# Rework of the closing phase: row sums inverted per pair of banks, final scaling shared by ScalarE and VectorE, last low-half checks and first loads reordered

A Trainium2 kernel in raw Bass, reviewed for correctness before it was run.

## The reference

~~~python
import numpy as np
import jax
import jax.numpy as jnp
def _softmax(x, axis=-1):
    return jax.nn.softmax(x, axis=axis)
def _gelu(x):
    return jax.nn.gelu(x, approximate=True)
def _silu(x):
    return jax.nn.silu(x)
def _sigmoid(x):
    return jax.nn.sigmoid(x)
def _layernorm(x, axis=-1, eps=1e-05):
    m = jnp.mean(x, axis=axis, keepdims=True)
    v = jnp.var(x, axis=axis, keepdims=True)
    return (x - m) / jnp.sqrt(v + eps)
def _scatter_add(tgt, idx, src, axis=0):
    return tgt.at[idx].add(src)
def _segment_sum(src, seg, n):
    return jax.ops.segment_sum(src, seg, n)
kernel_name = 'mk_rec_standalone_d1_rec_r8_a2f685'
def setup_inputs(seed: int=0):
    np.random.seed(seed)
    _w = jnp.asarray
    def _rec_inputs():
        import jax
        import jax.numpy as jnp
        _rk = jax.random.key(seed)
        r_entity_idxs = jax.random.bernoulli(jax.random.fold_in(_rk, 1), 0.5, (1024, 12500)).astype(jnp.float32)
        return r_entity_idxs
    r_entity_idxs = _rec_inputs()
    def _L0_rec_setup():
        import jax, jax.numpy as jnp
        import numpy as np
        BATCH = 256
        N_ENTITIES = 12500
        LATENT = 128
        key = jax.random.key(seed)
        k1, k2 = jax.random.split(key)
        entity_idxs = jax.random.randint(k1, (BATCH, N_ENTITIES), 0, 2).astype(jnp.float32)
        W = jax.random.normal(k2, (LATENT, N_ENTITIES), dtype=jnp.float32) * (1.0 / np.sqrt(N_ENTITIES))
        return {'entity_idxs': entity_idxs, 'W': W}
    _L0_rec_all = _L0_rec_setup()
    _L0_rec_in = {k: v for k, v in _L0_rec_all.items() if k in ('W',)}
    del _L0_rec_all
    return {'r_entity_idxs': r_entity_idxs, 'L0_rec_W': _L0_rec_in['W']}
def reference(r_entity_idxs, L0_rec_W):
    import jax
    import jax.numpy as jnp
    def _L0_rec_ref(entity_idxs, W):
        import jax, jax.numpy as jnp
        import numpy as np
        BATCH = 256
        N_ENTITIES = 12500
        LATENT = 128
        entities = jnp.einsum('be,le->bl', entity_idxs, W)
        s = jnp.sum(entity_idxs, axis=1)
        s_safe = jnp.where(s != 0, s, 1.0)
        scale = jnp.where(s != 0, 1.0 / s_safe, 1.0)
        return entities * scale[:, None]
    y = _L0_rec_ref(r_entity_idxs, L0_rec_W)
    return y
_drawn_inputs = setup_inputs
def setup_inputs(seed=0):
    import zlib
    import numpy as np
    out = dict(_drawn_inputs(seed))
    spreads = {}
    factors = {}
    for name, (base, spread) in spreads.items():
        noise = np.random.default_rng([zlib.crc32(name.encode()), seed]).standard_normal(out[name].shape)
        drawn = base * np.exp(spread * noise) if base else spread * noise
        out[name] = jnp.asarray(drawn.astype(out[name].dtype))
    for name, factor in factors.items():
        out[name] = (out[name] * factor).astype(out[name].dtype)
    return out
~~~

## The kernel before

This version passed the check below.

~~~python
from contextlib import ExitStack
import concourse.bass as bass
from concourse import mybir
F32 = mybir.dt.float32
BF16 = mybir.dt.bfloat16
U16 = mybir.dt.uint16
I32 = mybir.dt.int32
ALU = mybir.AluOpType
ACT = mybir.ActivationFunctionType
AX = mybir.AxisListType
P = 128
T = 8
CHUNK = 2
CHUNKS = T // CHUNK
SLOTS = 2
LOW, TOP = 0, 1
PARTS = 3
PIECE = 2
def rec_kernel(nc, x_t, w_t, out):
    E, B = x_t.shape
    L = w_t.shape[1]
    BANKS = B // P
    PIECES = BANKS // PIECE
    USERS = PIECE * P
    BLOCKS = E // (P * T)
    head_rows = E - BLOCKS * P * T
    head = [(r, min(P, head_rows - r)) for r in range(0, head_rows, P)]
    HEAD = len(head)
    ONES = PARTS * L
    N = ONES + 1
    LAST_COL = BLOCKS * CHUNKS
    CHECKS = LAST_COL + 2 * (PIECES - 1) + CHUNKS
    assert BLOCKS % 2 == 0 and BLOCKS >= 4 and HEAD == 2 and N < 512 and B % USERS == 0
    x_blocks = x_t[head_rows:E, :].rearrange("(n p j) b -> n p j b", p=P, j=T)
    w_blocks = w_t[head_rows:E, :].rearrange("(n p j) l -> n p j l", p=P, j=T)
    with ExitStack() as ctx:
        def sb(name, shape, dt):
            return ctx.enter_context(nc.sbuf_tensor(name, shape, dt))
        def sem(name):
            return ctx.enter_context(nc.semaphore(name))
        x_sb = sb("x_sb", [P, SLOTS, T, B], F32)
        w_raw = sb("w_raw", [P, SLOTS, T, L], F32)
        w_rest = sb("w_rest", [P, T, L], F32)
        w_parts = sb("w_parts", [P, SLOTS, T, N], BF16)
        low_max = sb("low_max", [P, CHECKS], F32)
        act_out = sb("act_out", [P, 2, CHUNK * B], BF16)
        any_low = sb("any_low", [P, 1], BF16)
        one = sb("one", [P, 1], BF16)
        inexact = sb("inexact", [1, 1], I32)
        row_sum = sb("row_sum", [P, BANKS, 3], F32)
        y_sum = sb("y_sum", [P, BANKS, L], F32)
        y = sb("y", [P, BANKS, L], F32)
        w_full = sb("w_full", [P, SLOTS, T, L + 1], F32)
        acc = ctx.enter_context(nc.psum_tensor("acc", [P, BANKS, 512], F32))
        x_top = x_sb[:, :, :, :].bitcast(BF16).rearrange("p s j (b h) -> p s j b h", h=2)[:, :, :, :, TOP]
        x_low = x_sb[:, :, :, :].bitcast(U16).rearrange("p s j (b h) -> p s j b h", h=2)[:, :, :, :, LOW]
        w_top = w_raw[:, :, :, :].bitcast(BF16).rearrange("p s j (l h) -> p s j l h", h=2)[:, :, :, :, TOP]
        rest_top = w_rest[:, :, :].bitcast(BF16).rearrange("p j (l h) -> p j l h", h=2)[:, :, :, TOP]
        def part(s, k, rows=P, tiles=slice(0, T)):
            return w_parts[0:rows, s, tiles, k * L:(k + 1) * L]
        WHOLE = [(P, slice(0, T))]
        SHORT = [(rows, slice(k, k + 1)) for k, (_, rows) in enumerate(head)]
        def chunk(c):
            return slice(c * CHUNK, (c + 1) * CHUNK)
        def users(q):
            return slice(q * USERS, (q + 1) * USERS)
        x_in = [[sem(f"x_in_{s}_{c}") for c in range(CHUNKS)] for s in range(SLOTS)]
        w_in = [sem(f"w_in_{s}") for s in range(SLOTS)]
        x_head_in = [sem(f"x_head_in_{k}") for k in range(HEAD)]
        w_head_in = sem("w_head_in")
        piece_in = [sem(f"piece_in_{q}") for q in range(PIECES - 1)]
        ones_set = sem("ones_set")
        hi_done = sem("hi_done")
        rest_done = sem("rest_done")
        mid_done = sem("mid_done")
        split_done = sem("split_done")
        products_done = sem("products_done")
        dve_checked = sem("dve_checked")
        act_checked = sem("act_checked")
        bank_full = sem("bank_full")
        lo_out = sem("lo_out")
        mid_added = sem("mid_added")
        sum_step = sem("sum_step")
        y_summed = sem("y_summed")
        y_ready = sem("y_ready")
        y_out = sem("y_out")
        low_known = sem("low_known")
        low_summed = sem("low_summed")
        path_known = sem("path_known")
        full_in = [sem(f"full_in_{s}") for s in range(SLOTS)]
        full_used = sem("full_used")
        full_bank = sem("full_bank")
        full_step = sem("full_step")
        full_inverse = sem("full_inverse")
        full_ready = sem("full_ready")
        full_out = sem("full_out")
        block = ctx.enter_context(nc.Block())
        @block.gpsimd
        def _(pool):
            nc.gpsimd.memset(w_parts[:, :, :, ONES:N], 1.0)
            nc.gpsimd.memset(w_full[:, :, :, L:L + 1], 1.0)
            nc.gpsimd.memset(one[:, :], 1.0)
            nc.gpsimd.memset(low_max[:, :], 0.0).then_inc(ones_set, 1)
        @block.sync
        def _(sp):
            def load_w(m, s):
                sp.dma_start(w_raw[:, s, :, :].rearrange("p j l -> p (j l)"),
                             w_blocks[m - 1].rearrange("p j l -> p (j l)")).then_inc(w_in[s], 16)
            def load_x(m, s, c):
                sp.dma_start(x_sb[:, s, chunk(c), :].rearrange("p j b -> p (j b)"),
                             x_blocks[m - 1, :, chunk(c), :].rearrange("p j b -> p (j b)")).then_inc(x_in[s][c], 16)
            def free_chunk(m, c):
                sp.wait_ge(products_done, m * CHUNKS + c + 1)
                sp.wait_ge(act_checked if c % 2 else dve_checked, m * CHUNKS + c + 1)
            for k, (row, rows) in enumerate(head):
                sp.dma_start(w_raw[0:rows, 0, k, :], w_t[row:row + rows, :]).then_inc(w_head_in, 16)
            for k, (row, rows) in enumerate(head):
                sp.dma_start(x_sb[0:rows, 0, k, :], x_t[row:row + rows, :]).then_inc(x_head_in[k], 16)
            load_w(1, 1)
            load_x(1, 1, 0)
            load_x(1, 1, 1)
            sp.wait_ge(split_done, 1)
            load_w(2, 0)
            load_x(1, 1, 2)
            load_x(1, 1, 3)
            with sp.Fori(1, BLOCKS // 2) as i:
                for s in range(SLOTS):
                    m = 2 * i + s
                    sp.wait_ge(split_done, m)
                    load_w(m + 1, 1 - s)
                    for c in range(CHUNKS):
                        free_chunk(m - SLOTS, c)
                        load_x(m, s, c)
            for c in range(CHUNKS):
                free_chunk(BLOCKS - SLOTS, c)
            for q in range(PIECES - 1):
                sp.dma_start(x_sb[:, 0, :, users(q)], x_blocks[BLOCKS - 1, :, :, users(q)]).then_inc(piece_in[q], 16)
            for c in range(CHUNKS):
                sp.dma_start(x_sb[:, 0, chunk(c), users(PIECES - 1)],
                             x_blocks[BLOCKS - 1, :, chunk(c), users(PIECES - 1)]).then_inc(x_in[0][c], 16)
            for q in range(PIECES):
                sp.wait_ge(y_ready, (q + 1) * PIECE)
                sp.dma_start(out[users(q), :].rearrange("(b p) l -> p b l", p=P),
                             y[:, q * PIECE:(q + 1) * PIECE, :]).then_inc(y_out, 16)
            sp.wait_ge(path_known, 1)
            with sp.If(sp.value_load(inexact[0:1, 0:1], min_val=0, max_val=1) != 0):
                def load_full(n, s):
                    sp.dma_start(w_full[:, s, :, 0:L], w_blocks[n]).then_inc(full_in[s], 16)
                    sp.dma_start(x_sb[:, s, :, :], x_blocks[n]).then_inc(full_in[s], 16)
                load_full(0, 0)
                load_full(1, 1)
                with sp.Fori(1, BLOCKS // 2) as i:
                    for s in range(SLOTS):
                        sp.wait_ge(full_used, 2 * i + s - 1)
                        load_full(2 * i + s, s)
                sp.wait_ge(full_used, BLOCKS - 1)
                for k, (row, rows) in enumerate(head):
                    sp.dma_start(w_full[0:rows, 0, k, 0:L], w_t[row:row + rows, :]).then_inc(full_in[0], 16)
                    sp.dma_start(x_sb[0:rows, 0, k, :], x_t[row:row + rows, :]).then_inc(full_in[0], 16)
                sp.wait_ge(y_out, 16 * PIECES)
                sp.wait_ge(full_ready, BANKS)
                sp.dma_start(out.rearrange("(b p) l -> p b l", p=P), y[:, :, :]).then_inc(full_out, 16)
                sp.wait_ge(full_out, 16)
            sp.wait_ge(y_out, 16 * PIECES)
        @block.scalar
        def _(act):
            def hi(s, shape=WHOLE):
                for rows, tiles in shape:
                    op = nc.scalar.activation(part(s, 0, rows, tiles), w_top[0:rows, s, tiles, :], ACT.Copy)
                op.then_inc(hi_done, 1)
            def mid(m, s, shape=WHOLE):
                act.wait_ge(rest_done, m + 1)
                for rows, tiles in shape:
                    op = nc.scalar.activation(part(s, 1, rows, tiles), rest_top[0:rows, tiles, :], ACT.Copy)
                op.then_inc(mid_done, 1)
            def low_sum(low, rows, buf, col, count):
                tiles, n = low.shape[1:]
                nc.scalar.activation(act_out[0:rows, buf, 0:tiles * n].rearrange("p (j b) -> p j b", j=tiles), low,
                                     ACT.Copy, accum_out=low_max[0:rows, bass.ds(col, 1)]).then_inc(act_checked, count)
            def check(m, s, c, landed):
                act.wait_ge(act_checked, m * CHUNKS + c - 3)
                act.wait_ge(x_in[s][c], landed)
                low_sum(x_low[:, s, chunk(c), :], P, c // 2, m * CHUNKS + c, 2)
            def step(m, s, x_landed, w_landed):
                act.wait_ge(w_in[1 - s], w_landed)
                act.wait_ge(products_done, m * CHUNKS)
                hi(1 - s)
                check(m, s, 1, x_landed)
                mid(m + 1, 1 - s)
                check(m, s, 3, x_landed)
            act.wait_ge(w_head_in, 16 * HEAD)
            hi(0, SHORT)
            mid(0, 0, SHORT)
            act.wait_ge(ones_set, 1)
            act.wait_ge(x_head_in[1], 16)
            low_sum(x_low[0:head[1][1], 0, 1:2, :], head[1][1], 0, 1, CHUNKS)
            act.wait_ge(w_in[1], 16)
            hi(1)
            mid(1, 1)
            with act.Fori(0, BLOCKS // 2 - 1) as i:
                step(2 * i + 1, 1, 16 * (i + 1), 16 * (i + 1))
                step(2 * i + 2, 0, 16 * (i + 1), 16 * (i + 2))
            step(BLOCKS - 1, 1, 16 * (BLOCKS // 2), 16 * (BLOCKS // 2))
            def lo_to_sbuf(b):
                act.wait_ge(bank_full, b + 1)
                nc.scalar.activation(y_sum[:, b, :], acc[:, b, 2 * L:3 * L], ACT.Copy).then_inc(lo_out, 1)
            def scale(b):
                act.wait_ge(y_summed, b + 1)
                nc.scalar.activation(y[:, b, :], y_sum[:, b, :], ACT.Copy,
                                     scale=row_sum[:, b, 2:3]).then_inc(y_ready, 1)
            for q in range(PIECES - 1):
                act.wait_ge(act_checked, LAST_COL - 2 + q)
                act.wait_ge(piece_in[q], 16)
                low_sum(x_low[:, 0, T // 2:T, users(q)], P, q % 2, LAST_COL + 2 * q + 1, 1)
                for b in range(q * PIECE, (q + 1) * PIECE):
                    lo_to_sbuf(b)
                    scale(b)
            for c in (1, 3):
                act.wait_ge(act_checked, LAST_COL + PIECES - 3 + c // 2)
                act.wait_ge(x_in[0][c], 16 * (BLOCKS // 2))
                low_sum(x_low[:, 0, chunk(c), users(PIECES - 1)], P, (PIECES - 1 + c // 2) % 2,
                        LAST_COL + 2 * (PIECES - 1) + c, 1)
            for b in range(BANKS - PIECE, BANKS):
                lo_to_sbuf(b)
            for b in range(BANKS - PIECE, BANKS):
                scale(b)
        @block.vector
        def _(dve):
            def rest(m, s, shape=WHOLE):
                dve.wait_ge(hi_done, m + 1)
                for rows, tiles in shape:
                    op = nc.vector.tensor_tensor(w_rest[0:rows, tiles, :], w_raw[0:rows, s, tiles, :],
                                                 part(s, 0, rows, tiles), ALU.subtract)
                op.then_inc(rest_done, 1)
            def lo(m, s, shape=WHOLE):
                dve.wait_ge(mid_done, m + 1)
                for rows, tiles in shape:
                    op = nc.vector.tensor_tensor(part(s, 2, rows, tiles), w_rest[0:rows, tiles, :],
                                                 part(s, 1, rows, tiles), ALU.subtract)
                op.then_inc(split_done, 1)
            def low_largest(low, rows, col, count):
                nc.vector.tensor_reduce(low_max[0:rows, bass.ds(col, 1)], low, AX.XY, ALU.max).then_inc(
                    dve_checked, count)
            def check(m, s, c, landed):
                dve.wait_ge(x_in[s][c], landed)
                low_largest(x_low[:, s, chunk(c), :], P, m * CHUNKS + c, 2)
            def step(m, s, x_landed):
                dve.wait_ge(split_done, m + 1)
                rest(m + 1, 1 - s)
                check(m, s, 0, x_landed)
                lo(m + 1, 1 - s)
                check(m, s, 2, x_landed)
            rest(0, 0, SHORT)
            lo(0, 0, SHORT)
            dve.wait_ge(ones_set, 1)
            dve.wait_ge(x_head_in[0], 16)
            low_largest(x_low[0:head[0][1], 0, 0:1, :], head[0][1], 0, CHUNKS)
            dve.wait_ge(split_done, 1)
            rest(1, 1)
            lo(1, 1)
            with dve.Fori(0, BLOCKS // 2 - 1) as i:
                step(2 * i + 1, 1, 16 * (i + 1))
                step(2 * i + 2, 0, 16 * (i + 1))
            step(BLOCKS - 1, 1, 16 * (BLOCKS // 2))
            def inverse_row_sum(b, s, stepped):
                nc.vector.tensor_scalar(row_sum[:, b, 0:1], s, 0.0, None, ALU.is_equal).then_inc(stepped, 1)
                dve.wait_ge(stepped, 2 * b + 1)
                nc.vector.tensor_tensor(row_sum[:, b, 1:2], s, row_sum[:, b, 0:1], ALU.add).then_inc(stepped, 1)
                dve.wait_ge(stepped, 2 * b + 2)
                return nc.vector.reciprocal(row_sum[:, b, 2:3], row_sum[:, b, 1:2])
            for q in range(PIECES):
                if q < PIECES - 1:
                    dve.wait_ge(piece_in[q], 16)
                    low_largest(x_low[:, 0, 0:T // 2, users(q)], P, LAST_COL + 2 * q, 1)
                else:
                    for c in (0, 2):
                        dve.wait_ge(x_in[0][c], 16 * (BLOCKS // 2))
                        low_largest(x_low[:, 0, chunk(c), users(q)], P, LAST_COL + 2 * q + c, 1)
                for b in range(q * PIECE, (q + 1) * PIECE):
                    dve.wait_ge(bank_full, b + 1)
                    dve.wait_ge(lo_out, b + 1)
                    nc.vector.tensor_tensor(y_sum[:, b, :], acc[:, b, L:2 * L], y_sum[:, b, :],
                                            ALU.add).then_inc(mid_added, 1)
                    inverse_row_sum(b, acc[:, b, ONES:N], sum_step)
                    dve.wait_ge(mid_added, b + 1)
                    nc.vector.tensor_tensor(y_sum[:, b, :], acc[:, b, 0:L], y_sum[:, b, :],
                                            ALU.add).then_inc(y_summed, 1)
            dve.wait_ge(act_checked, LAST_COL + PIECES + 1)
            dve.wait_ge(dve_checked, LAST_COL + PIECES + 1)
            nc.vector.tensor_reduce(any_low[:, :], low_max[:, :], AX.X, ALU.max).then_inc(low_known, 1)
            dve.wait_ge(low_summed, 1)
            nc.vector.tensor_scalar(inexact[0:1, 0:1], acc[0:1, 0, N:N + 1], 0.0, None,
                                    ALU.is_gt).then_inc(path_known, 1)
            dve.wait_ge(path_known, 1)
            with dve.If(dve.value_load(inexact[0:1, 0:1], min_val=0, max_val=1) != 0):
                dve.wait_ge(y_out, 16 * PIECES)
                for b in range(BANKS):
                    dve.wait_ge(full_bank, b + 1)
                    inverse_row_sum(b, acc[:, b, L:L + 1], full_step).then_inc(full_inverse, 1)
                    dve.wait_ge(full_inverse, b + 1)
                    nc.vector.tensor_scalar(y[:, b, :], acc[:, b, 0:L], row_sum[:, b, 2:3], None,
                                            ALU.mult).then_inc(full_ready, 1)
        @block.tensor
        def _(pe):
            def product(s, j, rows, b, first=False, last=False):
                return nc.tensor.matmul(acc[:, b, 0:N], x_top[0:rows, s, j, b * P:(b + 1) * P],
                                        w_parts[0:rows, s, j, :], start=first, stop=last)
            def step(m, s, x_landed):
                pe.wait_ge(split_done, m + 1)
                for c in range(CHUNKS):
                    pe.wait_ge(x_in[s][c], x_landed)
                    for j in range(c * CHUNK, (c + 1) * CHUNK):
                        for b in range(BANKS):
                            mm = product(s, j, P, b)
                    mm.then_inc(products_done, 1)
            pe.wait_ge(ones_set, 1)
            pe.wait_ge(split_done, 1)
            for k, (row, rows) in enumerate(head):
                pe.wait_ge(x_head_in[k], 16)
                for b in range(BANKS):
                    mm = product(0, k, rows, b, first=k == 0)
            mm.then_inc(products_done, CHUNKS)
            with pe.Fori(0, BLOCKS // 2 - 1) as i:
                step(2 * i + 1, 1, 16 * (i + 1))
                step(2 * i + 2, 0, 16 * (i + 1))
            step(BLOCKS - 1, 1, 16 * (BLOCKS // 2))
            pe.wait_ge(split_done, BLOCKS + 1)
            for q in range(PIECES - 1):
                pe.wait_ge(piece_in[q], 16)
                for b in range(q * PIECE, (q + 1) * PIECE):
                    for j in range(T):
                        mm = product(0, j, P, b, last=j == T - 1)
                    mm.then_inc(bank_full, 1)
            for c in range(CHUNKS):
                pe.wait_ge(x_in[0][c], 16 * (BLOCKS // 2))
                for b in range(BANKS - PIECE, BANKS):
                    for j in range(c * CHUNK, (c + 1) * CHUNK):
                        mm = product(0, j, P, b, last=j == T - 1)
                    if c == CHUNKS - 1:
                        mm.then_inc(bank_full, 1)
            pe.wait_ge(low_known, 1)
            nc.tensor.matmul(acc[0:1, 0, N:N + 1], any_low[:, :], one[:, :], start=True,
                             stop=True).then_inc(low_summed, 1)
            pe.wait_ge(path_known, 1)
            with pe.If(pe.value_load(inexact[0:1, 0:1], min_val=0, max_val=1) != 0):
                def product_full(s, j, rows, b, first, last):
                    return nc.tensor.matmul(acc[:, b, 0:L + 1], x_sb[0:rows, s, j, b * P:(b + 1) * P],
                                            w_full[0:rows, s, j, :], start=first, stop=last)
                def multiply_full(s, landed, first):
                    pe.wait_ge(full_in[s], landed)
                    for j in range(T):
                        for b in range(BANKS):
                            mm = product_full(s, j, P, b, first and j == 0, False)
                    mm.then_inc(full_used, 1)
                multiply_full(0, 32, True)
                multiply_full(1, 32, False)
                with pe.Fori(1, BLOCKS // 2) as i:
                    for s in range(SLOTS):
                        multiply_full(s, 32 * i + 32, False)
                pe.wait_ge(full_in[0], 32 * (BLOCKS // 2) + 32 * HEAD)
                for b in range(BANKS):
                    for k, (row, rows) in enumerate(head):
                        mm = product_full(0, k, rows, b, False, k == HEAD - 1)
                    mm.then_inc(full_bank, 1)
def kernel(r_entity_idxs, L0_rec_W):
    import numpy as np
    import concourse.bacc as bacc
    from concourse.bass_utils import run_bass_kernel_spmd
    nc = bacc.Bacc("TRN2", target_bir_lowering=False, num_devices=1)
    arrays = {"x_t": np.ascontiguousarray(np.asarray(r_entity_idxs).T),
              "w_t": np.ascontiguousarray(np.asarray(L0_rec_W).T)}
    x_t = nc.dram_tensor("x_t", arrays["x_t"].shape, F32, kind="ExternalInput").ap()
    w_t = nc.dram_tensor("w_t", arrays["w_t"].shape, F32, kind="ExternalInput").ap()
    out = nc.dram_tensor("out", (x_t.shape[1], w_t.shape[1]), F32, kind="ExternalOutput").ap()
    rec_kernel(nc, x_t, w_t, out)
    result = run_bass_kernel_spmd(nc, [arrays], core_ids=[0])
    return result.results[0]["out"]
~~~

## The change

The change shortens the tail after the last product and the wait at the start. VectorE now handles the zero test, safe sum and reciprocal for two PSUM banks in one instruction each, and interleaves them with the additions of the weight parts so that waits are hidden. ScalarE scales the even banks one piece later and VectorE scales the odd banks. The last low-half checks move behind the output work, and the first head tile of x is loaded before the head weights.

~~~diff
--- before.py
+++ after.py
@@ -90,9 +90,8 @@
         full_in = [sem(f"full_in_{s}") for s in range(SLOTS)]
         full_used = sem("full_used")
         full_bank = sem("full_bank")
         full_step = sem("full_step")
-        full_inverse = sem("full_inverse")
         full_ready = sem("full_ready")
         full_out = sem("full_out")
         block = ctx.enter_context(nc.Block())
         @block.gpsimd
@@ -111,12 +110,15 @@
                              x_blocks[m - 1, :, chunk(c), :].rearrange("p j b -> p (j b)")).then_inc(x_in[s][c], 16)
             def free_chunk(m, c):
                 sp.wait_ge(products_done, m * CHUNKS + c + 1)
                 sp.wait_ge(act_checked if c % 2 else dve_checked, m * CHUNKS + c + 1)
+            def load_x_head(k):
+                row, rows = head[k]
+                sp.dma_start(x_sb[0:rows, 0, k, :], x_t[row:row + rows, :]).then_inc(x_head_in[k], 16)
+            load_x_head(0)
             for k, (row, rows) in enumerate(head):
                 sp.dma_start(w_raw[0:rows, 0, k, :], w_t[row:row + rows, :]).then_inc(w_head_in, 16)
-            for k, (row, rows) in enumerate(head):
-                sp.dma_start(x_sb[0:rows, 0, k, :], x_t[row:row + rows, :]).then_inc(x_head_in[k], 16)
+            load_x_head(1)
             load_w(1, 1)
             load_x(1, 1, 0)
             load_x(1, 1, 1)
             sp.wait_ge(split_done, 1)
@@ -207,24 +209,27 @@
             def scale(b):
                 act.wait_ge(y_summed, b + 1)
                 nc.scalar.activation(y[:, b, :], y_sum[:, b, :], ACT.Copy,
                                      scale=row_sum[:, b, 2:3]).then_inc(y_ready, 1)
+            def check_last(k, low, col):
+                act.wait_ge(act_checked, LAST_COL - 2 + k)
+                low_sum(low, P, k % 2, col, 1)
             for q in range(PIECES - 1):
-                act.wait_ge(act_checked, LAST_COL - 2 + q)
                 act.wait_ge(piece_in[q], 16)
-                low_sum(x_low[:, 0, T // 2:T, users(q)], P, q % 2, LAST_COL + 2 * q + 1, 1)
+                check_last(q, x_low[:, 0, T // 2:T, users(q)], LAST_COL + 2 * q + 1)
+                if q:
+                    scale((q - 1) * PIECE)
                 for b in range(q * PIECE, (q + 1) * PIECE):
                     lo_to_sbuf(b)
-                    scale(b)
-            for c in (1, 3):
-                act.wait_ge(act_checked, LAST_COL + PIECES - 3 + c // 2)
-                act.wait_ge(x_in[0][c], 16 * (BLOCKS // 2))
-                low_sum(x_low[:, 0, chunk(c), users(PIECES - 1)], P, (PIECES - 1 + c // 2) % 2,
-                        LAST_COL + 2 * (PIECES - 1) + c, 1)
-            for b in range(BANKS - PIECE, BANKS):
+            q = PIECES - 1
+            act.wait_ge(x_in[0][1], 16 * (BLOCKS // 2))
+            check_last(q, x_low[:, 0, chunk(1), users(q)], LAST_COL + 2 * q + 1)
+            scale((q - 1) * PIECE)
+            for b in range(q * PIECE, (q + 1) * PIECE):
                 lo_to_sbuf(b)
-            for b in range(BANKS - PIECE, BANKS):
-                scale(b)
+            scale(q * PIECE)
+            act.wait_ge(x_in[0][3], 16 * (BLOCKS // 2))
+            check_last(q + 1, x_low[:, 0, chunk(3), users(q)], LAST_COL + 2 * q + 3)
         @block.vector
         def _(dve):
             def rest(m, s, shape=WHOLE):
                 dve.wait_ge(hi_done, m + 1)
@@ -261,31 +266,48 @@
             with dve.Fori(0, BLOCKS // 2 - 1) as i:
                 step(2 * i + 1, 1, 16 * (i + 1))
                 step(2 * i + 2, 0, 16 * (i + 1))
             step(BLOCKS - 1, 1, 16 * (BLOCKS // 2))
-            def inverse_row_sum(b, s, stepped):
-                nc.vector.tensor_scalar(row_sum[:, b, 0:1], s, 0.0, None, ALU.is_equal).then_inc(stepped, 1)
-                dve.wait_ge(stepped, 2 * b + 1)
-                nc.vector.tensor_tensor(row_sum[:, b, 1:2], s, row_sum[:, b, 0:1], ALU.add).then_inc(stepped, 1)
-                dve.wait_ge(stepped, 2 * b + 2)
-                return nc.vector.reciprocal(row_sum[:, b, 2:3], row_sum[:, b, 1:2])
+            def row_sum_is_zero(q, col):
+                banks = slice(q * PIECE, (q + 1) * PIECE)
+                return nc.vector.tensor_scalar(row_sum[:, banks, 0], acc[:, banks, col], 0.0, None, ALU.is_equal)
+            def safe_row_sum(q, col):
+                banks = slice(q * PIECE, (q + 1) * PIECE)
+                return nc.vector.tensor_tensor(row_sum[:, banks, 1], acc[:, banks, col], row_sum[:, banks, 0], ALU.add)
+            def inverse_row_sum(q):
+                banks = slice(q * PIECE, (q + 1) * PIECE)
+                return nc.vector.reciprocal(row_sum[:, banks, 2], row_sum[:, banks, 1])
+            def add_part(b, k):
+                return nc.vector.tensor_tensor(y_sum[:, b, :], acc[:, b, k * L:(k + 1) * L], y_sum[:, b, :], ALU.add)
+            def finish(q):
+                b, c = q * PIECE, q * PIECE + 1
+                dve.wait_ge(bank_full, (q + 1) * PIECE)
+                dve.wait_ge(lo_out, (q + 1) * PIECE)
+                row_sum_is_zero(q, ONES).then_inc(sum_step, 1)
+                add_part(b, 1).then_inc(mid_added, 1)
+                dve.wait_ge(sum_step, 3 * q + 1)
+                safe_row_sum(q, ONES).then_inc(sum_step, 1)
+                add_part(c, 1).then_inc(mid_added, 1)
+                dve.wait_ge(sum_step, 3 * q + 2)
+                inverse_row_sum(q).then_inc(sum_step, 1)
+                dve.wait_ge(mid_added, b + 1)
+                add_part(b, 0).then_inc(y_summed, 1)
+                dve.wait_ge(mid_added, c + 1)
+                add_part(c, 0).then_inc(y_summed, 1)
+                dve.wait_ge(sum_step, 3 * q + 3)
+                dve.wait_ge(y_summed, c + 1)
+                nc.vector.tensor_scalar(y[:, c, :], y_sum[:, c, :], row_sum[:, c, 2:3], None,
+                                        ALU.mult).then_inc(y_ready, 1)
             for q in range(PIECES):
                 if q < PIECES - 1:
                     dve.wait_ge(piece_in[q], 16)
                     low_largest(x_low[:, 0, 0:T // 2, users(q)], P, LAST_COL + 2 * q, 1)
                 else:
-                    for c in (0, 2):
-                        dve.wait_ge(x_in[0][c], 16 * (BLOCKS // 2))
-                        low_largest(x_low[:, 0, chunk(c), users(q)], P, LAST_COL + 2 * q + c, 1)
-                for b in range(q * PIECE, (q + 1) * PIECE):
-                    dve.wait_ge(bank_full, b + 1)
-                    dve.wait_ge(lo_out, b + 1)
-                    nc.vector.tensor_tensor(y_sum[:, b, :], acc[:, b, L:2 * L], y_sum[:, b, :],
-                                            ALU.add).then_inc(mid_added, 1)
-                    inverse_row_sum(b, acc[:, b, ONES:N], sum_step)
-                    dve.wait_ge(mid_added, b + 1)
-                    nc.vector.tensor_tensor(y_sum[:, b, :], acc[:, b, 0:L], y_sum[:, b, :],
-                                            ALU.add).then_inc(y_summed, 1)
+                    dve.wait_ge(x_in[0][0], 16 * (BLOCKS // 2))
+                    low_largest(x_low[:, 0, chunk(0), users(q)], P, LAST_COL + 2 * q, 1)
+                finish(q)
+            dve.wait_ge(x_in[0][2], 16 * (BLOCKS // 2))
+            low_largest(x_low[:, 0, chunk(2), users(q)], P, LAST_COL + 2 * q + 2, 1)
             dve.wait_ge(act_checked, LAST_COL + PIECES + 1)
             dve.wait_ge(dve_checked, LAST_COL + PIECES + 1)
             nc.vector.tensor_reduce(any_low[:, :], low_max[:, :], AX.X, ALU.max).then_inc(low_known, 1)
             dve.wait_ge(low_summed, 1)
@@ -293,14 +315,19 @@
                                     ALU.is_gt).then_inc(path_known, 1)
             dve.wait_ge(path_known, 1)
             with dve.If(dve.value_load(inexact[0:1, 0:1], min_val=0, max_val=1) != 0):
                 dve.wait_ge(y_out, 16 * PIECES)
-                for b in range(BANKS):
-                    dve.wait_ge(full_bank, b + 1)
-                    inverse_row_sum(b, acc[:, b, L:L + 1], full_step).then_inc(full_inverse, 1)
-                    dve.wait_ge(full_inverse, b + 1)
-                    nc.vector.tensor_scalar(y[:, b, :], acc[:, b, 0:L], row_sum[:, b, 2:3], None,
-                                            ALU.mult).then_inc(full_ready, 1)
+                for q in range(PIECES):
+                    dve.wait_ge(full_bank, (q + 1) * PIECE)
+                    row_sum_is_zero(q, L).then_inc(full_step, 1)
+                    dve.wait_ge(full_step, 3 * q + 1)
+                    safe_row_sum(q, L).then_inc(full_step, 1)
+                    dve.wait_ge(full_step, 3 * q + 2)
+                    inverse_row_sum(q).then_inc(full_step, 1)
+                    dve.wait_ge(full_step, 3 * q + 3)
+                    for b in range(q * PIECE, (q + 1) * PIECE):
+                        nc.vector.tensor_scalar(y[:, b, :], acc[:, b, 0:L], row_sum[:, b, 2:3], None,
+                                                ALU.mult).then_inc(full_ready, 1)
         @block.tensor
         def _(pe):
             def product(s, j, rows, b, first=False, last=False):
                 return nc.tensor.matmul(acc[:, b, 0:N], x_top[0:rows, s, j, b * P:(b + 1) * P],
~~~

## The check

The check is the build for the chip, then a run in the instruction-level simulator with its race detector on. The run must end, and the outputs must be finite and agree with the reference within bounds. The ways it can end:

A. it passes
B. a data race: two accesses to the same memory (SBUF, PSUM or DRAM) that nothing orders, a PSUM bank conflict among them
C. a semaphore race: a wait that different increments can meet, or an increment or clear that is not ordered with a wait and can change what the wait sees
D. deadlock or hang: instructions wait on each other for ever, whether the build finds the cycle, the simulator stops, or the run times out
E. NaN or inf turns up in an output or on the way
F. wrong values: finite, but they differ from the reference by more than the check allows
G. a read of memory that was never written or still holds another tile's data, or an access out of bounds
H. the build refuses the kernel: no space, an operand or instruction that the hardware rules do not allow, or a check of the builder such as low-precision accumulation
I. the chip stops the program with an error

## The review, before the run

Numbers: BANKS = 8, PIECES = 4, BLOCKS = 12, LAST_COL = 48, CHECKS = 58, ONES = 384, N = 385.

**`y_ready`, now incremented by two engines.** This place deserves the least trust. ScalarE increments it in `scale` for banks 0, 2, 4, 6, and VectorE at the end of `finish` for banks 1, 3, 5, 7. SP waits for `(q + 1) * PIECE`, so an increment of piece q+1 must not stand in for a missing one of piece q.
- VectorE's increment for bank 3 follows `dve.wait_ge(lo_out, 4)`. ScalarE issues `lo_to_sbuf(2)` and `lo_to_sbuf(3)` after `scale(0)`.
- ScalarE's `scale(2)` waits for `y_summed` 3. That comes from an add VectorE issues after its multiply of bank 1.
- So a third increment needs both of the first two, and the same argument repeats for every q. The order within a pair is free, but the wait needs both. The total is 8, as the last wait requires.
- `w_head_in` already sums two DMAs in flight against a wait for the total.

**Deadlock.** ScalarE runs check 0, lo 0, 1; check 1, scale 0, lo 2, 3; check 2, scale 2, lo 4, 5; check 3, scale 4, lo 6, 7, scale 6; check 4. `finish(q)` needs only `bank_full` and `lo_out` at 2q+2. Each `scale(2q)` comes after both lo copies of piece q. In its final product loops PE waits only for loads, and SP issues all final loads before its first `y_ready` wait. There is no cycle.

**`finish` counters.** `sum_step` rises by three per piece, and the waits are 3q+1, 3q+2, 3q+3. `mid_added` and `y_summed` rise by two, and the waits are b+1 = 2q+1 and c+1 = 2q+2. Every VectorE read of an earlier VectorE result has its own wait, which the Trainium skill's VectorE page demands. The multiply waits for both the reciprocal and the second add.

**`row_sum` read by ScalarE.** `scale(b)` waits only for `y_summed`, while the reciprocal is an earlier VectorE instruction. The old kernel used the same in-order cover, with no increment on its reciprocal.

**`act_out` double buffer.** `LAST_COL - 2 + k` gives 46 to 50. At k = 2 the value 48 does not prove check 0, which brings the count to 49. The old waits had the same values. Between checks 0 and 2 ScalarE waits in `scale(0)` for VectorE, which waited for `lo_out` 2, incremented after check 0. `scale(2)` covers checks 1 and 3, and `scale(4)` covers checks 2 and 4.

**PSUM banks.** `acc[:, banks, col]` reads two banks with a step of 512 floats. The Trainium skill's SBUF page reports such one-bank steps as working for VectorE. PE has finished both banks (`bank_full`) and ScalarE has read both (`lo_out`); any concurrent access is to other banks. The `start=True` matmul into bank 0 follows `low_known`, after all earlier readers.

**Check columns and totals.** VectorE writes 48, 50, 52, 54, 56 and ScalarE 49, 51, 53, 55, 57, each within 58. Each counter ends at 4 + 44 + 5 = 53, which matches `LAST_COL + PIECES + 1`. The `q` left after VectorE's loop is 3, as needed.

**Initialisation.** Every bank of `y` is written once. `row_sum` columns are written before being read.

**Loads.** `x_head_in[k]` stays one semaphore per tile, `w_head_in` still reaches 32, and destinations are disjoint. `x_in[0][c]` reaches 96 with five loop loads and one final load.

**Full path.** It is skipped for 0/1 inputs, whose low halves are zero. Its counts still work: `full_step` is 3q+1..3, `full_bank` 2q+2, `full_ready` 8.

**Numerics.** The arithmetic is the same fp32 arithmetic; only the engine multiplying odd banks changes.

**Shapes.** The new operands are `[128, 2]` strided views of one partition range, with at most one PSUM input per instruction.

Chances: A 0.81, B 0.05, C 0.07, D 0.01, E 0.005, F 0.015, G 0.01, H 0.025, I 0.005.

Forecast: A

## The result

The version passed the check.

## Why

**`y_ready` with two producers.** ScalarE adds one in `scale` for banks 0, 2, 4, 6. VectorE adds one at the end of `finish` for banks 1, 3, 5, 7. SP waits for `(q + 1) * PIECE`.

For q = 0 the wait is 2, and a third increment cannot come early. `scale(2)` needs `y_summed` 3, which comes from an add behind the multiply of bank 1, and `scale(2)` stands behind `scale(0)` on ScalarE. The multiply of bank 3 needs `dve.wait_ge(lo_out, (q + 1) * PIECE)` at 4, and `lo_to_sbuf(3)` stands behind `scale(0)`. The same holds for each later piece. If `scale(0)` were moved behind `lo_to_sbuf(3)`, banks 1 and 3 could meet the wait for 2 and SP could store bank 0 of `y` too early.

**`lo_out` taken in pairs.** `finish(q)` now needs both low copies of its piece. On ScalarE both stand before `scale(q * PIECE)`. Had the old loop body stayed, `lo_to_sbuf(b)` then `scale(b)`, it would have hung. `scale(0)` would stand before `lo_to_sbuf(1)` and wait for `y_summed` 1, while VectorE waited at `lo_out` 2 before its first add. The pairing needs both low copies before the piece's scale; putting the scale a whole piece later is more than that.

**VectorE's own chains.** `sum_step` rises by three a piece, and the waits 3q+1, 3q+2 and 3q+3 match it. `mid_added` and `y_summed` rise by two, with waits at b+1 and c+1. The multiply waits for both the reciprocal and the second add. Keeping the old wait `2 * b + 1` would have asked for the wrong counts from the second piece on.

**`act_out`.** `act.wait_ge(act_checked, LAST_COL - 2 + k)` is 48 at k = 2, but check 0 brings the count to 49. The wait alone does not cover the buffer. The `y_summed` wait in `scale(0)` does, since VectorE reaches that add only after `lo_out` 2, and both low copies follow check 0. `scale(2)` and `scale(4)` do the same for the later pairs.

**Two-bank reads.** In `finish`, `acc[:, banks, col]` is read after `bank_full` and `lo_out` both reach 2q+2. PE's products and ScalarE's copies in both banks are then done.

**The last checks.** They moved behind the output work, but `low_known` still stands behind `act_checked` and `dve_checked` at 53 = 4 + 44 + 5. The `start=True` matmul into bank 0 and the choice of path come after it.

**Loads.** Only their order changed. Each head tile of x keeps its own semaphore, and `w_head_in` is waited for at its full 32.

**Not settled.** The inputs are 0 or 1, so their low halves are zero and the full-precision branch was built but not run. Its counts are checked only by reading. Several arguments also lean on one engine finishing its instructions in order: `scale(b)` reads the reciprocal on the strength of the later add's `y_summed`. The earlier version passed with that same cover. Whether the detector would flag two writes to `act_out` by one engine is not shown, nor is any gain in time.

## On a chip

A simulator pass leaves open whether the reciprocal in `row_sum` has landed in SBUF when ScalarE sees `y_summed`, since ScalarE does not wait for the reciprocal's own increment, `sum_step` 3q+3. The Trainium skill's VectorE page measured stale reads between neighbouring VectorE instructions with no semaphore, and says one intervening VectorE instruction removes them; it does not measure this case with a reader on ScalarE. The full-precision branch was not run in the check, so nothing shown speaks for it on a chip.

## The review in hindsight

The forecast was right. The deciding step was the work on `y_ready`: the review asked whether a third increment could arrive before both of the first two, and closed both routes with `lo_out` 4 and `y_summed` 3. Writing out ScalarE's whole order then ruled out the hang that pairing could have brought.

It also saw that the `act_out` wait of 48 falls short of 49 and found the cover in the new place of `scale`. That was needed: the old waits had the same values, but the old kernel placed its scales differently, so its pass did not carry over by itself.

One small gap is real. In-order completion is named only for the reciprocal. The steps "a third increment needs both of the first two" and "incremented after check 0" rest on it too, for both engines, and the review does not say so.

## What to carry to other kernels

When a second engine starts to increment a semaphore, show for each wait that no increment of a later round can arrive before every increment of the current round. When per-item waits become per-pair waits, write out the partner engine's full order: everything the pair needs must stand before the first instruction that waits for the pair's result. When work is moved, look for buffers whose own wait is one short and which were covered by the old order, and derive that cover again.
